# A change to a kernel

A Trainium2 kernel in Tile for eight cores. Each change is traced through the code before it is run; then its result is given, and at the end why.

## The reference

~~~python
import numpy as np
import jax
import jax.numpy as jnp
def _softmax(x, axis=-1):
    return jax.nn.softmax(x, axis=axis)
def _gelu(x):
    return jax.nn.gelu(x, approximate=True)
def _silu(x):
    return jax.nn.silu(x)
def _sigmoid(x):
    return jax.nn.sigmoid(x)
def _layernorm(x, axis=-1, eps=1e-05):
    m = jnp.mean(x, axis=axis, keepdims=True)
    v = jnp.var(x, axis=axis, keepdims=True)
    return (x - m) / jnp.sqrt(v + eps)
def _scatter_add(tgt, idx, src, axis=0):
    return tgt.at[idx].add(src)
def _segment_sum(src, seg, n):
    return jax.ops.segment_sum(src, seg, n)
kernel_name = 'mk_xattn_ffn_d1_seqx_r4_bd3beb'
def setup_float32(seed: int=0):
    np.random.seed(seed)
    _w = jnp.asarray
    def _rec_inputs():
        import jax
        import jax.numpy as jnp
        _rk = jax.random.key(0)
        x = 7.22e-05 + 1 * jax.random.normal(jax.random.fold_in(_rk, 1), (2, 512, 256), jnp.float32)
        _lenS = 512 - jax.random.randint(jax.random.fold_in(_rk, 7), (2,), 0, max(1, 512 // 4) + 1, jnp.int32)
        _lenS2 = 1024 - jax.random.randint(jax.random.fold_in(_rk, 8), (2,), 0, max(1, 1024 // 4) + 1, jnp.int32)
        _ctx_1024P = jax.random.normal(jax.random.fold_in(_rk, 11), (2, 16, 256), jnp.float32)
        _ctx_1024c = jax.random.dirichlet(jax.random.fold_in(_rk, 511), 0.3 * jnp.ones((16,), jnp.float32), (2, 1024))
        _ctx_1024t = jnp.einsum('bsk,bkd->bsd', _ctx_1024c, _ctx_1024P)
        _ctx_1024t = _ctx_1024t * jax.lax.rsqrt(jnp.mean(jnp.square(_ctx_1024t)) + 1e-12) * 0.953939
        ctx_1024 = 4.13588e-05 + 0.999923 * (_ctx_1024t + 0.3 * jax.random.normal(jax.random.fold_in(_rk, 611), (2, 1024, 256), jnp.float32))
        return (x, ctx_1024)
    x, ctx_1024 = _rec_inputs()
    def _L0_xattn_setup():
        import jax, jax.numpy as jnp
        import numpy as np
        B, S, E, H = (4, 512, 256, 16)
        D = E // H
        key = jax.random.key(0)
        ks = jax.random.split(key, 12)
        s_in = 1.0 / np.sqrt(E)
        inp = {'query': jax.random.normal(ks[0], (B, S, E), jnp.float32), 'key': jax.random.normal(ks[1], (B, S, E), jnp.float32), 'value': jax.random.normal(ks[2], (B, S, E), jnp.float32), 'Wq': jax.random.normal(ks[3], (H, E, D), jnp.float32) * s_in, 'bq': jax.random.normal(ks[4], (H, D), jnp.float32) * s_in, 'Wk': jax.random.normal(ks[5], (H, E, D), jnp.float32) * s_in, 'bk': jax.random.normal(ks[6], (H, D), jnp.float32) * s_in, 'Wv': jax.random.normal(ks[7], (H, E, D), jnp.float32) * s_in, 'bv': jax.random.normal(ks[8], (H, D), jnp.float32) * s_in, 'Wo': jax.random.normal(ks[9], (E, E), jnp.float32) * s_in, 'bo': jax.random.normal(ks[10], (E,), jnp.float32) * s_in}
        return inp
    _L0_xattn_all = _L0_xattn_setup()
    _L0_xattn_in = {k: v for k, v in _L0_xattn_all.items() if k in ('Wq', 'bq', 'Wk', 'bk', 'Wv', 'bv', 'Wo', 'bo')}
    del _L0_xattn_all
    def _L0_ffn_setup():
        import math
        import jax, jax.numpy as jnp
        import numpy as np
        TOP_K = 2
        _GELU_C = math.sqrt(2.0 / math.pi)
        def gelu_new(x):
            return 0.5 * x * (1.0 + jnp.tanh(_GELU_C * (x + 0.044715 * x * x * x)))
        key = jax.random.key(0)
        ks = jax.random.split(key, 6)
        B, T, C, E, H = (2, 512, 256, 8, 1024)
        s_in = 1.0 / math.sqrt(C)
        s_hid = 1.0 / math.sqrt(H)
        return {'x': jax.random.normal(ks[0], (B, T, C), dtype=jnp.float32), 'router_w': jax.random.normal(ks[1], (E, C), dtype=jnp.float32) * s_in, 'w_fc': jax.random.normal(ks[2], (E, C, H), dtype=jnp.float32) * s_in, 'b_fc': jax.random.normal(ks[3], (E, H), dtype=jnp.float32) * 0.02, 'w_proj': jax.random.normal(ks[4], (E, H, C), dtype=jnp.float32) * s_hid, 'b_proj': jax.random.normal(ks[5], (E, C), dtype=jnp.float32) * 0.02}
    _L0_ffn_all = _L0_ffn_setup()
    _L0_ffn_in = {k: v for k, v in _L0_ffn_all.items() if k in ('router_w', 'w_fc', 'b_fc', 'w_proj', 'b_proj')}
    del _L0_ffn_all
    return {'x': x, 'ctx_1024': ctx_1024, 'L0_xattn_Wq': _L0_xattn_in['Wq'], 'L0_xattn_bq': _L0_xattn_in['bq'], 'L0_xattn_Wk': _L0_xattn_in['Wk'], 'L0_xattn_bk': _L0_xattn_in['bk'], 'L0_xattn_Wv': _L0_xattn_in['Wv'], 'L0_xattn_bv': _L0_xattn_in['bv'], 'L0_xattn_Wo': _L0_xattn_in['Wo'], 'L0_xattn_bo': _L0_xattn_in['bo'], 'L0_ffn_router_w': _L0_ffn_in['router_w'], 'L0_ffn_w_fc': _L0_ffn_in['w_fc'], 'L0_ffn_b_fc': _L0_ffn_in['b_fc'], 'L0_ffn_w_proj': _L0_ffn_in['w_proj'], 'L0_ffn_b_proj': _L0_ffn_in['b_proj']}
def reference_float32(x, ctx_1024, L0_xattn_Wq, L0_xattn_bq, L0_xattn_Wk, L0_xattn_bk, L0_xattn_Wv, L0_xattn_bv, L0_xattn_Wo, L0_xattn_bo, L0_ffn_router_w, L0_ffn_w_fc, L0_ffn_b_fc, L0_ffn_w_proj, L0_ffn_b_proj):
    import jax
    import jax.numpy as jnp
    def _L0_xattn_ref(query, key, value, Wq, bq, Wk, bk, Wv, bv, Wo, bo):
        import jax, jax.numpy as jnp
        import numpy as np
        B, S, E, H = (4, 512, 256, 16)
        D = E // H
        q = jnp.einsum('bse,hed->bhsd', query, Wq) + bq[None, :, None, :]
        k = jnp.einsum('bse,hed->bhsd', key, Wk) + bk[None, :, None, :]
        v = jnp.einsum('bse,hed->bhsd', value, Wv) + bv[None, :, None, :]
        scale = 1.0 / jnp.sqrt(jnp.asarray(D, q.dtype))
        scores = jnp.einsum('bhsd,bhtd->bhst', q, k) * scale
        weights = jax.nn.softmax(scores, axis=-1)
        attn = jnp.einsum('bhst,bhtd->bhsd', weights, v)
        x = attn.transpose(0, 2, 1, 3).reshape(query.shape[0], query.shape[1], -1)
        return x @ Wo + bo
    def _L0_ffn_ref(x, router_w, w_fc, b_fc, w_proj, b_proj):
        import math
        import jax, jax.numpy as jnp
        import numpy as np
        TOP_K = 2
        _GELU_C = math.sqrt(2.0 / math.pi)
        def gelu_new(x):
            return 0.5 * x * (1.0 + jnp.tanh(_GELU_C * (x + 0.044715 * x * x * x)))
        B, T, C = x.shape
        E = router_w.shape[0]
        N = B * T
        xf = x.reshape(N, C)
        logits = xf @ router_w.T
        probs = jax.nn.softmax(logits, axis=-1)
        topk_probs, topk_idx = jax.lax.top_k(probs, TOP_K)
        topk_probs = topk_probs / jnp.sum(topk_probs, axis=-1, keepdims=True)
        combine = jnp.zeros((N, E), dtype=x.dtype).at[jnp.arange(N)[:, None], topk_idx].add(topk_probs)
        h = gelu_new(jnp.einsum('nc,ech->neh', xf, w_fc) + b_fc)
        out = jnp.einsum('neh,ehc->nec', h, w_proj) + b_proj
        y = jnp.einsum('nec,ne->nc', out, combine)
        return y.reshape(B, T, C)
    x = x + _L0_xattn_ref(_layernorm(x, axis=-1), ctx_1024, ctx_1024, L0_xattn_Wq, L0_xattn_bq, L0_xattn_Wk, L0_xattn_bk, L0_xattn_Wv, L0_xattn_bv, L0_xattn_Wo, L0_xattn_bo)
    x = x + _L0_ffn_ref(_layernorm(x, axis=-1), L0_ffn_router_w, L0_ffn_w_fc, L0_ffn_b_fc, L0_ffn_w_proj, L0_ffn_b_proj)
    return x
_drawn_inputs = setup_float32
def setup_float32(seed=0):
    import zlib
    import numpy as np
    out = dict(_drawn_inputs(seed))
    spreads = {}
    factors = {'L0_xattn_bk': 8.0, 'L0_ffn_b_fc': 6.806, 'L0_ffn_b_proj': 4.464}
    for name, (base, spread) in spreads.items():
        noise = np.random.default_rng([zlib.crc32(name.encode()), seed]).standard_normal(out[name].shape)
        drawn = base * np.exp(spread * noise) if base else spread * noise
        out[name] = jnp.asarray(drawn.astype(out[name].dtype))
    for name, factor in factors.items():
        out[name] = (out[name] * factor).astype(out[name].dtype)
    return out
def setup_inputs():
    return {k: jnp.asarray(v).astype(jnp.bfloat16) for k, v in setup_float32(0).items()}
def reference(**inputs):
    out = reference_float32(**{k: v.astype(jnp.float32) for k, v in inputs.items()})
    return jax.tree.map(lambda v: v.astype(jnp.bfloat16), out)
~~~

## The kernel

This version passes the check below.

~~~python
import numpy as np
from concourse import mybir
import concourse.bass as bass
BF = mybir.dt.bfloat16
F32 = mybir.dt.float32
ALU = mybir.AluOpType
AF = mybir.ActivationFunctionType
AX = mybir.AxisListType
P = 128
HT = 64
ORDER = (
    "idb ln1 masks tc0 xn_ wkc0 w0 wqc0 tb ce00 ce01 tx w1 bc w2 xt k00 q0 tc1 ke00a qbd00 w3 ke00b "
    "w4 wkc1 qbd01 qx0 w5 S0 ce10 ce11 k10 wqc1 X0 k01 ke10 S1 w6 w7 ke01 w8 X1 v3a v3b S2 ve3 S3 X2 "
    "q1 k11 qbd10 sa_p qbd11 qx1 X3 S4 ke11 v0a v0b sa_v X4 S5 ve0 sb_p v1a X5 sb_v v1b S6 ve1 v2a "
    "X6 S7 sr_p v2b sr_v AV0 ve2 X7 AV1 S8 AV2 X8 S9 AV3 AV4 X9 AV5 S10 AV6 X10 AV7 S11 hm8 km00 "
    "km01 km10 km11 c1vA X11 S12 c2pA AV8 c2vA X12 S13 c3pA X13 S14 c3vA AV9 AV10 X14 AV11 S15 AV12 "
    "X15 AV13 bnd_w bnd_p bnd_v c4vA AV14 c5vA c4pA c4wA AV15 fcA0 c1vB fcA4 biA0 c2pB fcA1 biA4 "
    "fcA2 c2vB fcA6 biA1 c3pB biA2 geA0 fcA7 c3vB fcA3 pjA0 biA3 biA6 geA1 c5pA fcA5 c4vB c5wA biA7 "
    "c4pB pjA1 c4wB biA5 geA3 c6pA c5vB fcB0 geA2 c6vA fcB2 biB0 c5pB c6aA fcB1 c6wA c5wB fcB3 cbA0 "
    "biB1 pjA3 cbA1 geB0 biB2 c6pB pjA2 c6vB biB3 c6aB c7pA fcB4 c6wB geB1 c7vA fcB6 cbA2 biB4 c7pB "
    "fcB5 cbA3 fcB7 biB5 pjB0 biB6 geB2 biB7 pjB1 c7vB cbB0 geB3 c8pA pjB2 cbB1 c8vA finA c8pB pjB3 "
    "cbB2 c8vB cbB3 finB ldr"
).split()
SCORE_LIMIT = 80.0
def input_shard_spec():
    return {
        "x": ("core_a", ("core_b", "hbm"), None),
        "ctx_1024": ("core_a", None, None),
    }
def kernel(tc, ins, outs):
    nc = tc.nc
    out = outs[0]
    x_in = ins["x"][0]
    ctx_in = ins["ctx_1024"][0]
    cp = tc.alloc_tile_pool(name="const", bufs=1)
    wp = tc.alloc_tile_pool(name="wts", bufs=1)
    wk = tc.alloc_tile_pool(name="work", bufs=1)
    ep = tc.alloc_tile_pool(name="exps", bufs=8)
    psS = tc.alloc_tile_pool(name="psS", bufs=2, space=bass.MemoryType.PSUM)
    psM = tc.alloc_tile_pool(name="psM", bufs=2, space=bass.MemoryType.PSUM)
    psC = tc.alloc_tile_pool(name="psC", bufs=1, space=bass.MemoryType.PSUM)
    psA = tc.alloc_tile_pool(name="psA", bufs=1, space=bass.MemoryType.PSUM)
    x_sb = wk.tile([P, 256], BF, name="x_sb")
    x_h = wk.tile([HT, 2, 256], BF, name="x_h")
    ctx_sb = wk.tile([P, 8, 256], BF, name="ctx_sb")
    wqr = wp.tile([P, 2, 8, 2, 16], BF, name="wqr")
    wkr = wp.tile([P, 2, 8, 2, 16], BF, name="wkr")
    wq = wp.tile([P, 2, 2, 8, 16], BF, name="wq")
    wkk = wp.tile([P, 2, 2, 8, 16], BF, name="wkk")
    wv = wp.tile([P, 16, 2, 16], BF, name="wv")
    wo = wp.tile([P, 2, 256], BF, name="wo")
    br1 = wp.tile([4, P], BF, name="br1")
    br2 = wp.tile([66, P], BF, name="br2")
    bo = wp.tile([1, 256], BF, name="bo")
    rw = wp.tile([8, 256], BF, name="rw")
    bp = wp.tile([8, 256], BF, name="bp")
    wfc = [wp.tile([P, 2, 1024], BF, name=f"wfc{e}") for e in range(8)]
    wpr = [wp.tile([P, 8, 256], BF, name=f"wpr{e}") for e in range(8)]
    ones1 = cp.tile([1, P], BF, name="ones1")
    mhalf = cp.tile([P, 1], F32, name="mhalf")
    identf = cp.tile([P, P], F32, name="identf")
    identb = cp.tile([P, P], BF, name="identb")
    zz = cp.tile([P, 512], BF, name="zz")
    hmask = cp.tile([P, 4], F32, name="hmask")
    hmask8 = cp.tile([P, 8], F32, name="hmask8")
    junk = cp.tile([P, 1], BF, name="junk")
    v_sb = wk.tile([P, 8, 16, 17], BF, name="v_sb")
    with tc.manual_schedule():
        ctx_v = ctx_in.rearrange("(p t) c -> p t c", p=P)
        wq_v = ins["L0_xattn_Wq"].rearrange("h (p j) d -> p h (j d)", j=2)
        wk_v = ins["L0_xattn_Wk"].rearrange("h (p j) d -> p h (j d)", j=2)
        wo_v = ins["L0_xattn_Wo"].rearrange("(r q d) c -> q r d c", q=2, d=16)
        nc.sync.dma_start(out=x_sb[:], in_=x_in)
        nc.scalar.dma_start(out=ctx_sb[:, 0:4, :], in_=ctx_v[:, 0:4, :])
        nc.sync.dma_start(out=wkr[:, 0], in_=wk_v[:, 0:8])
        nc.scalar.dma_start(out=wqr[:, 0], in_=wq_v[:, 0:8])
        nc.sync.dma_start(out=br1[2:4, :], in_=ins["L0_xattn_bk"].rearrange("(g h) d -> g (h d)", g=2))
        nc.sync.dma_start(out=br1[0:2, :], in_=ins["L0_xattn_bq"].rearrange("(g h) d -> g (h d)", g=2))
        nc.sync.dma_start(out=ctx_sb[:, 4:8, :], in_=ctx_v[:, 4:8, :])
        nc.sync.dma_start(out=wv[:], in_=ins["L0_xattn_Wv"].rearrange("h (p j) d -> p h (j d)", j=2))
        nc.sync.dma_start(out=wkr[:, 1], in_=wk_v[:, 8:16])
        nc.sync.dma_start(out=wqr[:, 1], in_=wq_v[:, 8:16])
        def load_fc(e):
            nc.sync.dma_start(out=wfc[e][:], in_=ins["L0_ffn_w_fc"][e].rearrange("(p j) h -> p j h", j=2))
        load_fc(0)
        nc.sync.dma_start(out=br2[0:64, :], in_=ins["L0_ffn_b_fc"].rearrange("e (k p) -> (e k) p", p=P))
        nc.sync.dma_start(out=br2[64:66, :].rearrange("q (r d) -> q r d", d=16),
                          in_=ins["L0_xattn_bv"].rearrange("(r q) d -> q r d", q=2))
        load_fc(1)
        for q in range(2):
            nc.sync.dma_start(out=wo[:, q, :], in_=wo_v[q])
        nc.sync.dma_start(out=x_h[:], in_=x_in.rearrange("(f p) c -> p f c", f=2))
        nc.sync.dma_start(out=bo[:], in_=ins["L0_xattn_bo"].rearrange("(o c) -> o c", o=1))
        load_fc(2)
        nc.sync.dma_start(out=rw[:], in_=ins["L0_ffn_router_w"][:, :])
        nc.sync.dma_start(out=bp[:], in_=ins["L0_ffn_b_proj"][:, :])
        for e in range(3, 8):
            load_fc(e)
        for e in range(8):
            nc.sync.dma_start(out=wpr[e][:], in_=ins["L0_ffn_w_proj"][e].rearrange("(k p) c -> p k c", p=P))
        nc.gpsimd.memset(identf[:], 0.0)
        nc.gpsimd.affine_select(out=identf[:], in_=identf[:], compare_op=ALU.not_equal, fill=1.0, base=0,
                                pattern=[[-1, P]], channel_multiplier=1)
        nc.vector.memset(zz[:], 0.0)
        nc.scalar.activation(junk[:], zz[:, 0:1], AF.Exp)
        nc.gpsimd.memset(mhalf[:], -0.5)
        nc.vector.memset(ones1[:], 1.0)
        def stats(src, n, name):
            st = wk.tile([n, 6], F32, name=f"st_{name}")
            mv = wk.tile([n, 2], F32, name=f"mv_{name}")
            rs = wk.tile([n, 1], F32, name=f"rs_{name}")
            ve = wk.tile([n, 1], F32, name=f"ve_{name}")
            nc.vector.bn_stats(st[:], src)
            nc.vector.bn_aggr(mv[:], st[:])
            nc.vector.tensor_scalar(ve[:], mv[:, 1:2], 1e-5, None, ALU.add)
            nc.gpsimd.tensor_tensor(rs[:], ve[:], mhalf[0:n, :], ALU.pow)
            return mv, rs
        steps = {}
        def step(f, name=None):
            steps[name or f.__name__] = f
            return f
        nc.gpsimd.memset(v_sb[:, :, :, 16:17], 1.0)
        st1 = {}
        @step
        def idb():
            nc.vector.tensor_copy(identb[:], identf[:])
        @step
        def ln1():
            st1["mv"], st1["rs"] = stats(x_sb[:], P, "a")
        @step
        def masks():
            nc.vector.tensor_reduce(hmask[:], identf[:].rearrange("p (r h d) -> p h r d", r=2, d=16), axis=AX.XY, op=ALU.add)
        def relay(dst, src, g):
            def f():
                nc.gpsimd.tensor_copy(dst[:, g].rearrange("p j h d -> p h j d"), src[:, g])
            return f
        for g in range(2):
            step(relay(wkk, wkr, g), f"wkc{g}")
            step(relay(wq, wqr, g), f"wqc{g}")
        ctxT = wk.tile([P, 2, 8, P], BF, name="ctxT")
        kT = wk.tile([P, 2, 8, P], BF, name="kT")
        qbd = wk.tile([P, 2, 2, 4, HT], BF, name="qbd")
        xn = wk.tile([P, 256], BF, name="xn")
        xnT = wk.tile([P, 2, P], BF, name="xnT")
        bcol1 = wp.tile([P, 4], F32, name="bcol1")
        tpcs = {}
        def ctx_transpose(hf):
            tpc = psS.tile([P, 2, 4, P], BF, name=f"tpc{hf}", tag="s")
            tpcs[hf] = tpc
            for j in range(2):
                for t in range(4):
                    nc.tensor.transpose(tpc[:, j, t, :], ctx_sb[:, hf * 4 + t, j::2], identb[:])
        def ctx_ev(hf, j):
            dst = ctxT[:, j, hf * 4:hf * 4 + 4, :]
            if j == 0:
                nc.scalar.copy(dst, tpcs[hf][:, j])
            else:
                nc.vector.tensor_copy(dst, tpcs[hf][:, j])
        kps, vps = {}, {}
        def k_mm(g, hf):
            kp = psM.tile([P, 4, P], F32, name=f"kp{g}{hf}", tag="m")
            for j in range(2):
                nc.tensor.matmul(kp[:], lhsT=wkk[:, g, j], rhs=ctxT[:, j, hf * 4:hf * 4 + 4, :],
                                 start=(j == 0), stop=(j == 1))
            kps[g, hf] = kp
        def k_ev(g, hf, lo, hi, on_act):
            dst = kT[:, g, hf * 4 + lo:hf * 4 + hi, :]
            src = kps[g, hf][:, lo:hi, :]
            if on_act:
                nc.scalar.activation(dst, src, AF.Identity, bias=bcol1[:, 2 + g:3 + g])
            else:
                nc.vector.tensor_scalar(dst, src, bcol1[:, 2 + g:3 + g], None, ALU.add)
        def v_proj(t2, t):
            if t == 0:
                vps[t2] = psM.tile([P, 2, 256], F32, name=f"vp{t2}", tag="m")
            for j in range(2):
                nc.tensor.matmul(vps[t2][:, t, :], lhsT=ctxT[:, j, t2 * 2 + t, :], rhs=wv[:, :, j, :],
                                 start=(j == 0), stop=(j == 1))
        def v_ev(t2):
            nc.vector.tensor_copy(v_sb[:, t2 * 2:t2 * 2 + 2, :, 0:16],
                                  vps[t2][:].rearrange("p t (h d) -> p t h d", h=16))
        qps = {}
        def q_mm(g):
            qp = psM.tile([P, P], F32, name=f"qp{g}", tag="m")
            for j in range(2):
                nc.tensor.matmul(qp[:], lhsT=wq[:, g, j], rhs=xnT[:, j, :], start=(j == 0), stop=(j == 1))
            qps[g] = qp
        def q_bd(g, hf):
            nc.vector.scalar_tensor_tensor(qbd[:, g, hf],
                                           qps[g][:, hf * HT:hf * HT + HT].unsqueeze(1).to_broadcast([P, 4, HT]),
                                           bcol1[:, g:g + 1], hmask[:].unsqueeze(2).to_broadcast([P, 4, HT]),
                                           ALU.add, ALU.mult)
        units = [(hf, g, tq) for hf in range(2) for g in range(2) for tq in range(4)]
        sps, ess = {}, {}
        avs = {}
        def S(u):
            hf, g, tq = units[u]
            sp = psS.tile([P, 2, 2, 4, HT], F32, name=f"sp{u}", tag="s")
            sps[u] = sp
            for t in range(2):
                for r in range(2):
                    sl = slice(64 * r, 64 * r + 64)
                    nc.tensor.matmul(sp[:, r, t], lhsT=kT[sl, g, tq * 2 + t, :], rhs=qbd[sl, g, hf],
                                     start=True, stop=True)
        def X(u):
            es = ep.tile([P, 2, 2, 4, HT], BF, name=f"es{u}", tag="es")
            ess[u] = es
            nc.scalar.activation(es[:], sps[u][:], AF.Exp, scale=0.25)
        def AV(u):
            hf, g, tq = units[u]
            first = u % 8 == 0
            if first:
                avs[hf] = psA.tile([P, 8, 34], F32, name=f"av{hf}", tag="av")
            av = avs[hf]
            for k in range(8):
                t, i = k // 4, k % 4
                pr = g * 4 + i
                nc.tensor.matmul(av[:, pr, :], lhsT=ess[u][:, i // 2, t, (i % 2) * 2:(i % 2) * 2 + 2, :],
                                 rhs=v_sb[:, tq * 2 + t, 2 * pr:2 * pr + 2, :],
                                 start=(first and k == 0), stop=(u % 8 == 7 and k == 7), skip_group_check=True)
        wtile = psA.tile([P, 512], F32, name="warm", tag="av")
        def warm(n):
            for _ in range(n):
                nc.tensor.matmul(wtile[:], lhsT=zz[:, 0:P], rhs=zz[:], start=True, stop=True)
        warm(6)
        def warm_s():
            nc.tensor.matmul(wtile[:, 0:256], lhsT=zz[:, 0:P], rhs=zz[:, 0:256], start=True, stop=True)
        for i in range(12):
            step(warm_s, f"w{i}")
        @step
        def xn_():
            nc.vector.tensor_scalar(xn[:], x_sb[:], st1["mv"][:, 0:1], st1["rs"][:], ALU.subtract, ALU.mult)
        @step
        def tx():
            st1["tpx"] = psM.tile([P, 2, P], BF, name="tpx1", tag="m")
            for j in range(2):
                nc.tensor.transpose(st1["tpx"][:, j, :], xn[:, j::2], identb[:])
        @step
        def xt():
            nc.vector.tensor_copy(xnT[:], st1["tpx"][:])
        @step
        def tb():
            st1["tpb"] = psC.tile([P, 4], BF, name="tpb", tag="c")
            nc.tensor.transpose(st1["tpb"][:], br1[:], identb[0:4, 0:4])
        @step
        def bc():
            nc.vector.tensor_copy(bcol1[:], st1["tpb"][:])
        for hf in range(2):
            step(lambda hf=hf: ctx_transpose(hf), f"tc{hf}")
            for j in range(2):
                step(lambda hf=hf, j=j: ctx_ev(hf, j), f"ce{hf}{j}")
        for g in range(2):
            step(lambda g=g: q_mm(g), f"q{g}")
            for hf in range(2):
                step(lambda g=g, hf=hf: q_bd(g, hf), f"qbd{g}{hf}")
            for hf in range(2):
                step(lambda g=g, hf=hf: k_mm(g, hf), f"k{g}{hf}")
                if g == 0 and hf == 0:
                    step(lambda: k_ev(0, 0, 0, 2, True), "ke00a")
                    step(lambda: k_ev(0, 0, 2, 4, True), "ke00b")
                else:
                    step(lambda g=g, hf=hf: k_ev(g, hf, 0, 4, False), f"ke{g}{hf}")
        for t2 in range(4):
            for t in range(2):
                step(lambda t2=t2, t=t: v_proj(t2, t), f"v{t2}{'ab'[t]}")
            step(lambda t2=t2: v_ev(t2), f"ve{t2}")
        for u in range(16):
            step(lambda u=u: S(u), f"S{u}")
            step(lambda u=u: X(u), f"X{u}")
            step(lambda u=u: AV(u), f"AV{u}")
        bcol2 = wp.tile([P, 66], F32, name="bcol2")
        rwT = wp.tile([P, 2, 8], F32, name="rwT")
        bvb = wp.tile([P, 2, HT], BF, name="bvb")
        xres = wk.tile([HT, 2, 256], F32, name="xres")
        acc = [wk.tile([P, 256], F32, name=f"acc{hf}") for hf in range(2)]
        fin = wk.tile([P, 256], BF, name="fin")
        side = {}
        @step
        def sa_p():
            side["b2"] = psC.tile([P, 66], BF, name="tpb2", tag="c")
            nc.tensor.transpose(side["b2"][:], br2[:], identb[0:66, 0:66])
        @step
        def sa_v():
            nc.vector.tensor_copy(bcol2[:], side["b2"][:])
            nc.vector.tensor_copy(bvb[:], bcol2[:, 64:66].unsqueeze(2).to_broadcast([P, 2, HT]))
        @step
        def sr_p():
            side["r"] = psC.tile([P, 2, 8], BF, name="tpr", tag="c")
            for j in range(2):
                nc.tensor.transpose(side["r"][:, j, :], rw[:, j::2], identb[0:8, 0:8])
        @step
        def sr_v():
            nc.vector.tensor_copy(rwT[:], side["r"][:])
        @step
        def sb_p():
            bvo = psC.tile([HT, 256], F32, name="bvo", tag="c")
            side["bvo"] = bvo
            nc.tensor.matmul(bvo[:], lhsT=ones1[:, 0:HT], rhs=bo[:], start=True, stop=False)
            for q in range(2):
                nc.tensor.matmul(bvo[:], lhsT=bvb[:, q, :], rhs=wo[:, q, :], start=False, stop=(q == 1))
        @step
        def sb_v():
            for hf in range(2):
                nc.vector.tensor_tensor(xres[:, hf, :], side["bvo"][:], x_h[:, hf, :], ALU.add)
        for hf in range(2):
            nc.gpsimd.memset(acc[hf][HT:P, :], 0.0)
        kmx = wk.tile([P, 2], F32, name="kmx")
        qmx = wk.tile([P, 2], F32, name="qmx")
        prd = wk.tile([P, 2], F32, name="prd")
        safe = wk.tile([1, 1], mybir.dt.int32, name="safe")
        @step
        def hm8():
            nc.vector.tensor_reduce(hmask8[:], identf[:].rearrange("p (h d) -> p h d", d=16), axis=AX.X, op=ALU.add)
        kmq = wk.tile([P, 2, 2], F32, name="kmq")
        for g in range(2):
            for hf in range(2):
                step(lambda g=g, hf=hf: nc.vector.tensor_reduce(kmq[:, g, hf:hf + 1], kT[:, g, hf * 4:hf * 4 + 4, :],
                                                                axis=AX.XY, op=ALU.max, apply_absolute_value=True), f"km{g}{hf}")
            step(lambda g=g: nc.vector.tensor_reduce(qmx[:, g:g + 1], qps[g][:], axis=AX.X, op=ALU.max, apply_absolute_value=True), f"qx{g}")
        @step
        def bnd_w():
            nc.vector.tensor_tensor(kmx[:], kmq[:, :, 0], kmq[:, :, 1], ALU.max)
            nc.vector.scalar_tensor_tensor(prd[:], bcol1[:, 0:2], -1.0, bcol1[:, 0:2], ALU.mult, ALU.max)
            nc.vector.tensor_tensor(qmx[:], qmx[:], prd[:], ALU.add)
            nc.vector.tensor_tensor(prd[:], kmx[:], qmx[:], ALU.mult)
        @step
        def bnd_p():
            side["bnd"] = psC.tile([1, 16], F32, name="bnd", tag="c")
            for g in range(2):
                nc.tensor.matmul(side["bnd"][:, g * 8:g * 8 + 8], lhsT=prd[:, g:g + 1], rhs=hmask8[:], start=True, stop=True)
        @step
        def bnd_v():
            bm = wk.tile([1, 1], F32, name="bm")
            nc.vector.tensor_reduce(bm[:], side["bnd"][:], axis=AX.X, op=ALU.max)
            nc.vector.tensor_scalar(safe[:], bm[:], SCORE_LIMIT / 0.25, None, ALU.is_le)
        @step
        def ldr():
            side["safe"] = nc.values_load(safe[0:1, 0:1], min_val=0, max_val=1)
        xbT = [wk.tile([P, 2, HT], BF, name=f"xbT{hf}") for hf in range(2)]
        csel = [wk.tile([P, 4], F32, name=f"csel{hf}") for hf in range(2)]
        def chain(hf, reg=step, sx="", src=None):
            st = {}
            def c1v():
                av = avs[hf] if src is None else src[hf]
                rden = wk.tile([P, 8, 2], F32, name=f"rden{hf}{sx}")
                at = wk.tile([P, 8, 16], F32, name=f"at{hf}{sx}")
                if src is None:
                    nc.vector.reciprocal(rden[:], av[:, :, 16::17])
                else:
                    nc.vector.reciprocal(rden[:], av[:, :, 16:17].to_broadcast([P, 8, 2]))
                for par in range(2):
                    sl = slice(par * HT, par * HT + HT)
                    o = par * 17 if src is None else 0
                    nc.vector.tensor_tensor(at[sl], av[sl, :, o:o + 16],
                                            rden[sl, :, par:par + 1].to_broadcast([HT, 8, 16]), ALU.mult)
                st["at"] = at
            def c2p():
                st["tpa"] = psC.tile([P, P], F32, name=f"tpa{hf}{sx}", tag="c")
                nc.tensor.transpose(st["tpa"][:], st["at"][:], identf[:])
            def c2v():
                hi = wk.tile([P, 2, HT], BF, name=f"ahi{hf}{sx}")
                lo = wk.tile([P, 2, HT], BF, name=f"alo{hf}{sx}")
                src = st["tpa"][:].rearrange("p (q s) -> p q s", q=2)
                nc.vector.tensor_copy(hi[:], src)
                nc.vector.tensor_tensor(lo[:], src, hi[:], ALU.subtract)
                st["hl"] = (hi, lo)
            def c3p():
                op = psC.tile([HT, 256], F32, name=f"op{hf}{sx}", tag="c")
                k = 0
                for a in st["hl"]:
                    for q in range(2):
                        nc.tensor.matmul(op[:], lhsT=a[:, q, :], rhs=wo[:, q, :], start=(k == 0), stop=(k == 3))
                        k += 1
                st["op"] = op
            def c3v():
                nc.vector.tensor_tensor(acc[hf][0:HT, :], st["op"][:], xres[:, hf, :], ALU.add)
                st["mv"], st["rs"] = stats(acc[hf][0:HT, :], HT, f"b{hf}{sx}")
            def c4v():
                xb = wk.tile([HT, 256], BF, name=f"xb{hf}{sx}")
                nc.vector.tensor_scalar(xb[:], acc[hf][0:HT, :], st["mv"][:, 0:1], st["rs"][:], ALU.subtract, ALU.mult)
                st["xb"] = xb
            def c4p():
                tp = psC.tile([P, 2, HT], BF, name=f"tpxb{hf}{sx}", tag="c")
                for j in range(2):
                    nc.tensor.transpose(tp[:, j, :], st["xb"][:, j::2], identb[0:HT, 0:HT])
                st["tpxb"] = tp
            def c4w():
                nc.vector.tensor_copy(xbT[hf][:], st["tpxb"][:])
            def c5v():
                xf = wk.tile([HT, 256], F32, name=f"xf{hf}{sx}")
                nc.vector.tensor_scalar(xf[:], acc[hf][0:HT, :], st["mv"][:, 0:1], st["rs"][:], ALU.subtract, ALU.mult)
                st["xf"] = xf
            def c5p():
                tp = psC.tile([P, 2, HT], F32, name=f"tpxf{hf}{sx}", tag="c")
                for j in range(2):
                    nc.tensor.transpose(tp[:, j, :], st["xf"][:, j::2], identf[0:HT, 0:HT])
                st["tpxf"] = tp
            def c5w():
                xfT = wk.tile([P, 2, HT], F32, name=f"xfT{hf}{sx}")
                nc.vector.tensor_copy(xfT[:], st["tpxf"][:])
                st["xfT"] = xfT
            def c6p():
                lg = psC.tile([P, 8], F32, name=f"lg{hf}{sx}", tag="c")
                for q in range(2):
                    for j in range(2):
                        nc.tensor.matmul(lg[q * HT:q * HT + HT, :], lhsT=st["xfT"][:, j, :], rhs=rwT[:, j, :],
                                         start=(j == 0), stop=(j == 1))
                st["lg"] = lg
            def c6v():
                l_sb = wk.tile([P, 8], F32, name=f"l_sb{hf}{sx}")
                m8 = wk.tile([P, 8], F32, name=f"m8{hf}{sx}")
                sm = wk.tile([P, 1], F32, name=f"sm{hf}{sx}")
                mk = wk.tile([P, 8], F32, name=f"mk{hf}{sx}")
                nc.vector.tensor_copy(l_sb[:], st["lg"][:])
                nc.vector.max(m8[:], l_sb[:])
                nc.vector.tensor_scalar(sm[:], m8[:, 0:1], m8[:, 1:2], -0.5, ALU.add, ALU.mult)
                nc.vector.tensor_scalar(mk[:], l_sb[:], m8[:, 1:2], 0.5, ALU.is_ge, ALU.mult)
                st.update(l=l_sb, sm=sm, mk=mk)
            def c6a():
                th = wk.tile([P, 8], F32, name=f"th{hf}{sx}")
                nc.scalar.activation(th[:], st["l"][:], AF.Tanh, bias=st["sm"][:])
                st["th"] = th
            def c6w():
                th, mk = st["th"], st["mk"]
                for q in range(2):
                    sl = slice(q * HT, q * HT + HT)
                    nc.vector.scalar_tensor_tensor(csel[hf][sl, :], th[sl, q::2], 1.0, mk[sl, q::2], ALU.add, ALU.mult)
                cm = wk.tile([HT, 8], F32, name=f"cm{hf}{sx}")
                nc.vector.scalar_tensor_tensor(cm[:], th[0:HT, :], 1.0, mk[0:HT, :], ALU.add, ALU.mult)
                st["cm"] = cm
            def c7p():
                st["tpcm"] = psC.tile([8, HT], F32, name=f"tpcm{hf}{sx}", tag="c")
                nc.tensor.transpose(st["tpcm"][:], st["cm"][:], identf[0:HT, 0:HT])
            def c7v():
                st["cmT"] = wk.tile([8, HT], BF, name=f"cmT{hf}{sx}")
                nc.vector.tensor_copy(st["cmT"][:], st["tpcm"][:])
            def c8p():
                st["pb"] = psC.tile([HT, 256], F32, name=f"pb{hf}{sx}", tag="c")
                nc.tensor.matmul(st["pb"][:], lhsT=st["cmT"][:], rhs=bp[:], start=True, stop=True)
            def c8v():
                nc.vector.tensor_tensor(acc[hf][0:HT, :], acc[hf][0:HT, :], st["pb"][:], ALU.add)
            for f in (c1v, c2p, c2v, c3p, c3v, c4v, c4p, c4w, c5v, c5p, c5w, c6p, c6v, c6a, c6w, c7p, c7v, c8p, c8v):
                reg(f, f"{f.__name__}{'AB'[hf]}")
        gls, hbs, hps, yps = {}, {}, {}, {}
        def fc_mm(dst, hf, e):
            for k in range(8):
                for j in range(2):
                    nc.tensor.matmul(dst[:, k, :], lhsT=wfc[e][:, j, k * P:(k + 1) * P],
                                     rhs=xbT[hf][:, j, :], start=(j == 0), stop=(j == 1))
        cfg = dict(early=4, sx="")
        def fc(hf, e):
            if hf == 0 and e < cfg["early"]:
                hp = psM.tile([P, 8, HT], F32, name=f"hq{hf}{e}{cfg['sx']}", tag="m")
                hps[hf, e] = hp[:]
            elif e % 2 == 0:
                hp = psS.tile([P, 16, HT], F32, name=f"hp{hf}{e}{cfg['sx']}", tag="s")
                hps[hf, e], hps[hf, e + 1] = hp[:, 0:8, :], hp[:, 8:16, :]
            fc_mm(hps[hf, e], hf, e)
        def bias(hf, e):
            pr = e // 2
            if e % 2 == 0:
                hbs[hf, pr] = ep.tile([P, 16, HT], BF, name=f"hb{hf}{pr}{cfg['sx']}", tag="hb")
            nc.vector.tensor_tensor(hbs[hf, pr][:, (e % 2) * 8:(e % 2) * 8 + 8, :], hps[hf, e],
                                    bcol2[:, e * 8:e * 8 + 8].unsqueeze(2).to_broadcast([P, 8, HT]), ALU.add)
        def gelu(hf, pr):
            gl = ep.tile([P, 16, HT], BF, name=f"gl{hf}{pr}{cfg['sx']}", tag="gl")
            nc.scalar.activation(gl[:], hbs[hf, pr][:], AF.Gelu_apprx_tanh)
            gls[hf, pr] = gl
        def proj(hf, pr):
            yp = psM.tile([P, 256], F32, name=f"yp{hf}{pr}{cfg['sx']}", tag="m")
            yps[hf, pr] = yp
            gl = gls[hf, pr]
            for k in range(8):
                for q in range(2):
                    nc.tensor.matmul(yp[q * HT:q * HT + HT, :], lhsT=gl[:, q * 8 + k, :], rhs=wpr[2 * pr + q][:, k, :],
                                     start=(k == 0), stop=(k == 7), skip_group_check=True)
        def comb(hf, pr):
            nc.vector.scalar_tensor_tensor(acc[hf][:], yps[hf, pr][:], csel[hf][:, pr:pr + 1], acc[hf][:],
                                           ALU.mult, ALU.add)
        def finish(hf):
            nc.vector.tensor_tensor(fin[hf * HT:hf * HT + HT, :], acc[hf][0:HT, :], acc[hf][HT:P, :], ALU.add)
        for hf in range(2):
            chain(hf)
            n = "AB"[hf]
            for e in range(8):
                step(lambda hf=hf, e=e: fc(hf, e), f"fc{n}{e}")
                step(lambda hf=hf, e=e: bias(hf, e), f"bi{n}{e}")
            for pr in range(4):
                step(lambda hf=hf, pr=pr: gelu(hf, pr), f"ge{n}{pr}")
                step(lambda hf=hf, pr=pr: proj(hf, pr), f"pj{n}{pr}")
                step(lambda hf=hf, pr=pr: comb(hf, pr), f"cb{n}{pr}")
            step(lambda hf=hf: finish(hf), f"fin{n}")
        for name in ORDER:
            steps[name]()
    with tc.If(side["safe"] == 0):
        avm = {}
        for hf in range(2):
            avm[hf] = psA.tile([P, 8, 17], F32, name=f"avm{hf}", tag="av")
            for h in range(16):
                g, r, h4 = h // 8, (h // 4) % 2, h % 4
                pr, par = h // 2, h % 2
                rs = slice(64 * r, 64 * r + 64)
                sc = psS.tile([HT, 8, P], F32, name=f"sc{hf}{h}", tag="s")
                for t4 in range(2):
                    nc.tensor.matmul(sc[:, t4 * 4:t4 * 4 + 4, :], lhsT=qbd[rs, g, hf, h4, :],
                                     rhs=kT[rs, g, t4 * 4:t4 * 4 + 4, :], start=True, stop=True)
                rmx = wk.tile([HT, 1], F32, name=f"rmx{hf}{h}", tag="rmx")
                nc.vector.tensor_reduce(rmx[:], sc[:], axis=AX.XY, op=ALU.max)
                nc.vector.tensor_scalar(rmx[:], rmx[:], -0.25, None, ALU.mult)
                em = ep.tile([HT, 8, P], BF, name=f"em{hf}{h}", tag="em", bufs=2)
                nc.scalar.activation(em[:], sc[:], AF.Exp, scale=0.25, bias=rmx[:])
                emt_p = psM.tile([P, 8, HT], BF, name=f"emtp{hf}{h}", tag="m")
                for t in range(8):
                    nc.tensor.transpose(emt_p[:, t, :], em[:, t, :], identb[0:HT, 0:HT])
                emt = ep.tile([P, 8, HT], BF, name=f"emt{hf}{h}", tag="emt", bufs=2)
                nc.vector.tensor_copy(emt[:], emt_p[:])
                for t in range(8):
                    nc.tensor.matmul(avm[hf][par * HT:par * HT + HT, pr, :], lhsT=emt[:, t, :], rhs=v_sb[:, t, h, :],
                                     start=(pr == 0 and t == 0), stop=(pr == 7 and t == 7), skip_group_check=True)
            again = {}
            chain(hf, lambda f, n: again.__setitem__(n, f), "m", avm)
            for f in again.values():
                f()
        cfg.update(early=0, sx="m")
        for hf in range(2):
            for pr in range(4):
                for e in (2 * pr, 2 * pr + 1):
                    fc(hf, e)
                    bias(hf, e)
                gelu(hf, pr)
                proj(hf, pr)
                comb(hf, pr)
            finish(hf)
    every = wk.tile([P, 8, 256], BF, name="every")
    with tc.collective(replica_groups=[list(range(8))], shared_outs=[every[:]], sems=1) as cc:
        (recv,) = cc.sems
        cc.remote_dma_broadcast_einops(every[:], fin[:], remote_sem=recv, repeat="R p f -> S p R f")
        cc.wait_inc(recv, 16, acquire=[every[:]])
    out_v = out[:, :, :].flatten_outer_dims().rearrange("(r p) c -> p r c", p=P)
    nc.sync.dma_start(out=out_v, in_=every[:])
    for p in (psA, psC, psM, psS, ep, wk, wp, cp):
        p.release()
~~~

## The check

Each version is built for the chip and then run in the instruction-level simulator with its race detector on. The run must end, and the outputs must be finite and agree with the reference within bounds. A version can fail by a data race, a semaphore race, a deadlock, NaN or inf, wrong values, a read of memory that it has not written, or a refusal by the build. The simulator fills memory that was never written with NaN and refuses most reads of bytes that still belong to an earlier tile. Tile gives a tile its slot at its first write; tiles of one tag take their slots in the order in which the code first writes them, while other ready work may be reordered; a deadlock over slots is found when the kernel is built.

## Change 1, to the kernel above

~~~diff
--- before.py
+++ after.py
@@ -21,7 +21,7 @@
     "fcB5 cbA3 fcB7 biB5 pjB0 biB6 geB2 biB7 pjB1 c7vB cbB0 geB3 c8pA pjB2 cbB1 c8vA finA c8pB pjB3 "
     "cbB2 c8vB cbB3 finB ldr"
 ).split()
-SCORE_LIMIT = 80.0
+SCORE_LIMIT = 1.0
 def input_shard_spec():
     return {
         "x": ("core_a", ("core_b", "hbm"), None),
@@ -517,6 +517,7 @@
                 for t in range(8):
                     nc.tensor.matmul(avm[hf][par * HT:par * HT + HT, pr, :], lhsT=emt[:, t, :], rhs=v_sb[:, t, h, :],
                                      start=(pr == 0 and t == 0), stop=(pr == 7 and t == 7), skip_group_check=True)
+            nc.gpsimd.memset(acc[hf][HT:P, :], 0.0)
             again = {}
             chain(hf, lambda f, n: again.__setitem__(n, f), "m", avm)
             for f in again.values():
~~~

### Trace

1. Hunks. (a) `SCORE_LIMIT` goes from 80.0 to 1.0; it feeds one immediate in `bnd_v`, hence the register read by `tc.If(side["safe"] == 0)`. (b) `nc.gpsimd.memset(acc[hf][HT:P, :], 0.0)` is added in the If, once per `hf`, on SBUF partitions 64-127 of `acc[hf]`. No pool tag, PSUM bank or explicit semaphore is added.

2. Hunk (a). `safe = (bm <= SCORE_LIMIT / 0.25)`: the limit drops from 320 to 4. `bm` is the largest, over 16 heads, of a 16-term sum of max|k| times (max|q| + |bq|). With q and k near unit spread, each term is around 10, so `bm` is far above 4. `safe` becomes 0 and the If body, so far only built, now executes. Its contents must be traced.

3. Are the operands still alive? `qbd`, `kT`, `v_sb`, `xres`, `wfc`, `wpr`, `rwT` and `bp` are single tiles of bufs=1 pools, and nothing overwrites them after their steps. `av1`, holder of the one `psA` slot, is last read by `c1vB`, so `avm0` can take it. `avm1` is first written after `avm0`'s readers in `c1v`, in code order.

4. Scores. For h=0: g=0, r=0, h4=0. For h=7: g=0, r=1, h4=3, rows 64-127. For h=15: g=1, r=1, h4=3. `hmask` leaves only 16 of the 64 rows of `qbd` nonzero, so the product is that head's score. Each `t4` writes 512 fp32, one 2 KiB bank; `sc` is 4096 bytes, like `sp`. Row tiles 0 and 64 meet in one slot only after the intervening `rmx` and `em` reads release it.

5. Softmax. `rmx` is the maximum over 1024 keys times -0.25, so exp(0.25*sc + rmx) is at most 1, with no overflow. Eight transposes give 8*64*2 = 1024 bytes of `emt_p`, within a `psM` bank. `emt` feeds K=128, M=64 matmuls with 17 columns, the last being ones.

6. Does the accumulation in `avm` lose data? `start` holds for pr=0, t=0: h=0 on partitions 0-63 and h=1 on 64-127. The Trainium skill's PSUM page says such a start clears the bits of the bank in the quadrants written. Each half is therefore cleared once; h=2 to 15 find clear columns, overwrite at t=0 and add for t=1..7. All 8*17 columns on 128 partitions are written before `c1v`.

7. `c1v` with `src` broadcasts column 16 and multiplies columns 0:16 for each half. This gives at[(par s), pr, d], the layout of the fast path. The local `src` of `c2v` does not touch the closure's. `again` keeps insertion order c1v to c8v, so every `st` entry is set before its use, and each `psC` tile is read before the next is first written.

8. Hunk (b). Is anything counted twice? After the fast path, `acc[hf][0:64]` holds attention plus FFN, and 64:128 holds odd-expert sums. `c3v` rewrites 0:64 outright from `op` and `xres`. The upper half has no other overwrite in the branch: `comb` adds to it. The new memset supplies the zero, and `comb` for pr=0..3 adds afterwards.

9. Is the memset ordered? Its earlier neighbours on this tile are `comb` and `finish` on VectorE, its later ones the branch's `comb`. These overlap on a tracked tile, so Tile adds waits for WAR and RAW. On Pool the adjacent work is the `pow` in `stats` on other tiles. An SBUF fp32 memset is legal on GpSimd, and the same slice was written so earlier.

10. FFN rerun. `early=0` sends each pair to one `psS` tile: e=0 allocates, e=1 uses columns 8:16; likewise e=6 and 7. `csel[hf]` and `xbT[hf]` were rewritten by each half's chain. `yp` groups sit in separate quadrants. `hb` and `gl` rotate over eight slots whose old readers are finished. `finish` rewrites both halves of `fin` before the broadcast.

11. Could cores diverge? The collective lies outside the If, so every core reaches its send and wait whichever way it branched.

12. Weighing: no step left a fault open. The riskiest new access is the Pool memset between VectorE uses of `acc`; tracked overlap orders it, and `c3v` covers the other half. A residual risk is the first execution of the branch itself. The forecast is a pass.

Verdict before the run: it passes the check (chance of passing: 88 in 100).

### Result

The version passed the check.

## Why change 1 passed

A near version gave wrong values:

~~~text
AssertionError: relative error 3.353214e-01 > 2e-2
assert 0.3353213526580799 < 0.02
~~~

From that version to this one:

~~~diff
--- before.py
+++ after.py
@@ -518,4 +518,5 @@
                     nc.tensor.matmul(avm[hf][par * HT:par * HT + HT, pr, :], lhsT=emt[:, t, :], rhs=v_sb[:, t, h, :],
                                      start=(pr == 0 and t == 0), stop=(pr == 7 and t == 7), skip_group_check=True)
+            nc.gpsimd.memset(acc[hf][HT:P, :], 0.0)
             again = {}
             chain(hf, lambda f, n: again.__setitem__(n, f), "m", avm)
~~~

With `SCORE_LIMIT = 1.0` the test is `bm <= 4.0`. `bm` was above that on at least one core, so `tc.If(side["safe"] == 0)` executed its arm there: the two versions differ only in one line inside that arm, and one failed where the other passed.

The easiest place to break is `acc[hf]`. When the arm starts, the fast path has already run `comb` four times per half, so partitions `HT:P` hold the odd experts' weighted sums. The arm repeats the attention from the scores on, the chain and the FFN. `c3v` overwrites only `acc[hf][0:HT, :]`, while `comb` reads and adds to all of `acc[hf][:]`, and `finish` adds the upper half to the lower. Without a reset, the odd experts' contribution is counted twice: finite numbers, wrong by the reported `3.353214e-01` against `2e-2`.

`nc.gpsimd.memset(acc[hf][HT:P, :], 0.0)` in the arm prevents that. It follows the fast path's `comb` and `finish` and precedes the arm's `comb` on the same tile, so Tile orders it by tracked overlap. The deciding rule comes from the code: an accumulator that is run again needs every part that is added to reset. In the kernel with limit 80.0 the arm must have been skipped, since that kernel passed without a reset in it, and the one memset per half before the fast path was enough.

On a chip. No chip run of this version is shown, and a pass in the simulator leaves that open.

The trace in hindsight. The forecast was right. Step 8 decided it: `c3v` rewrites partitions 0 to 63 outright, and only the new memset clears 64 to 127 before `comb` adds. The near version's error confirms that, and that the arm executes, which step 2 estimated from roughly unit spreads without computing `bm`. Step 2's "q and k near unit spread" holds but leaves out a factor: `factors` multiplies `L0_xattn_bk` by 8.0, so with standard deviation 1/16 the k bias alone has spread about 0.5, and k about 1.1, the weights' part being near 1. This only raises `bm`. Step 8's "attention plus FFN" is too wide: partitions 0 to 63 hold only the even experts' part of the FFN and its output bias; the step's conclusion is unchanged. The pass also settles the residual doubt of step 12, the first execution of the arm in the simulator.

To carry over. When a change makes a recomputing arm execute, list each accumulator that the first pass already filled and find, partition range by partition range, the line in the arm that overwrites or clears it before the first add.
